# A change to a kernel

A Trainium2 kernel in raw Bass. Each change is traced through the code before it is run; then its result is given, and at the end why.

## The inputs

From the reference program:

~~~python
kernel_name = 'mk_xattn_ffn_d2_seqx_r8_6fc798'
~~~

The reference program's inputs, by name, type and shape:

~~~text
x: float32 [4, 512, 128]
ctx_1024: float32 [4, 77, 128]
mask_Bx1xSxS2_fk0: float32 [4, 1, 512, 77]
L0_xattn_Wq: float32 [128, 128]
L0_xattn_bq: float32 [128]
L0_xattn_Wk: float32 [128, 128]
L0_xattn_bk: float32 [128]
L0_xattn_Wv: float32 [128, 128]
L0_xattn_bv: float32 [128]
L0_xattn_Wo: float32 [128, 128]
L0_xattn_bo: float32 [128]
L0_ffn_wqkv: float32 [2, 128, 1536]
L0_ffn_q_scale: float32 [2, 64]
L0_ffn_k_scale: float32 [2, 64]
L0_ffn_wo: float32 [2, 512, 128]
L0_ffn_ln_g: float32 [2, 128]
L0_ffn_ln_b: float32 [2, 128]
L0_ffn_w1: float32 [2, 128, 682]
L0_ffn_b1: float32 [2, 682]
L0_ffn_w2: float32 [2, 341, 128]
L0_ffn_b2: float32 [2, 128]
L1_xattn_Wq: float32 [128, 128]
L1_xattn_bq: float32 [128]
L1_xattn_Wk: float32 [128, 128]
L1_xattn_bk: float32 [128]
L1_xattn_Wv: float32 [128, 128]
L1_xattn_bv: float32 [128]
L1_xattn_Wo: float32 [128, 128]
L1_xattn_bo: float32 [128]
L1_ffn_ln1_w: float32 [128]
L1_ffn_ln1_b: float32 [128]
L1_ffn_ln2_w: float32 [128]
L1_ffn_ln2_b: float32 [128]
L1_ffn_Wqkv: float32 [128, 384]
L1_ffn_bqkv: float32 [384]
L1_ffn_Wo: float32 [128, 128]
L1_ffn_bo: float32 [128]
L1_ffn_gate_W: float32 [128, 8]
L1_ffn_fc1_w: float32 [8, 512, 128]
L1_ffn_fc1_b: float32 [8, 512]
L1_ffn_fc2_w: float32 [8, 128, 512]
L1_ffn_fc2_b: float32 [8, 128]
~~~

## The kernel

This version passes the check below. Parts that the changes do not touch are left out, as marked.

~~~python
from contextlib import ExitStack
import concourse.bass as bass
from concourse import mybir
from concourse.alu_op_type import AluOpType as ALU
F32 = mybir.dt.float32
ACT = mybir.ActivationFunctionType
X_AXIS = mybir.AxisListType.X
P = 128
BATCH, SEQ, CTX = 4, 512, 77
STREAMS = 2
TURN, USE = 2, 3
TILES = SEQ // P
HEADS, HD = 16, 8
LAYERS, LHEADS, LHD, WIN = 2, 8, 64, 64
PAIRS = LHEADS // 2
VN = 96
VW = (LHEADS - 1) * (LHD + 1) + VN + 1
HID = 341
EXPERTS, FFN = 8, 512
FC = FFN // P
EXPERT_SLOTS = 4
TOPK = 6
HALF = SEQ // 2
SCALE = float(HD) ** -0.5
QK_SCALE = 8.0
EPS = 1e-5
NEG = -1e15
SENTINEL = -3.0e38
REPLACED = -3.3e38
WEIGHTS = (
    [("aq", P), ("ak", P), ("av", P), ("ao", 4 * P), ("abq", 1), ("abk", 1), ("abv", P), ("abo", P)]
    + [(f"{n}{l}", LHD) for l in range(LAYERS) for n in ("qs", "ks")]
# ... lines 33 to 38 left out
CONSTS = [("ident", P), ("nident", P), ("headmask", HEADS), ("ind", HEADS), ("nind", HEADS), ("local", 2 * P),
          ("causal", SEQ), ("rot", TILES * 2 * 2 * LHD), ("dft", TILES * SEQ), ("idft", TILES * SEQ)]
def columns(parts):
    at, out = 0, {}
    for name, n in parts:
        out[name] = (at, at + n)
        at += n
    return out, at
WCOL, WTOTAL = columns(WEIGHTS)
CCOL, CTOTAL = columns(CONSTS)
STAY = WCOL["qkv0"][0]
LAYER_COLS = WCOL["qkv1"][0] - STAY
PLACES = [max(LAYER_COLS, 2 * TILES * SEQ, EXPERT_SLOTS * 2 * FFN), max(LAYER_COLS, WTOTAL - WCOL["ln1w"][0])]
CAUSAL_UNITS = [(t, list(range(h, h + n))) for t, n in enumerate((4, 2, 1, 1)) for h in range(0, HEADS, n)]
LAST_UNIT = [max(u for u, (t, _) in enumerate(CAUSAL_UNITS) if t == tile) for tile in range(TILES)]
class Ring:
    def __init__(self, sem, name, banks):
        self.banks = banks
        self.full = [sem(f"{name}_full{i}") for i in range(len(banks))]
        self.free = [sem(f"{name}_free{i}") for i in range(len(banks))]
        self.at = {}
    def reused(self):
        s, n = len(self.at) % len(self.banks), len(self.at) // len(self.banks)
        return (self.free[s], n) if n else None
    def take(self, key):
        assert key not in self.at, key
        i = len(self.at)
        self.at[key] = (i % len(self.banks), i // len(self.banks))
        return self.bank(key)
    def bank(self, key):
        return self.banks[self.at[key][0]]
    def filled(self, key):
        s, n = self.at[key]
        return self.full[s], n + 1
    def emptied(self, key):
        s, n = self.at[key]
        return self.free[s], n + 1
    def fill(self, key):
        return self.full[self.at[key][0]]
    def empty(self, key):
        return self.free[self.at[key][0]]
class Marks:
    def __init__(self, sem, name, keys):
        self.sem = sem(name)
        self.n = {k: i + 1 for i, k in enumerate(keys)}
    def done(self, key):
        return self.sem, self.n[key]
NA, ND = 4 * TILES, len(CAUSAL_UNITS)
class Stream:
    def __init__(self, index, sem, sb, psum):
# ... lines 89 to 93 left out
        self.maskb = sb("maskb" + s, [P, TILES, CTX])
        normal = sb("normal" + s, [P, 2, 512])
        self.ntok = normal[:, 0, :].rearrange("p (t d) -> p t d", t=TILES)
        self.nT = normal[:, 1, :]
        self.hT = sb("hT" + s, [P, SEQ])
        self.QT = sb("QT" + s, [P, SEQ])
        self.probs = sb("probs" + s, [P, 2, 512])
        self.probsT = sb("probsT" + s, [P, 2, 512])
        region = sb("region" + s, [P, REGION])
        def part(at, *shape, rows=P):
            n = 1
            for d in shape:
                n *= d
            assert at + n <= REGION
            flat = region[0:rows, at:at + n]
            if len(shape) == 1:
                return flat
            if len(shape) == 2:
                return flat.rearrange("p (a b) -> p a b", a=shape[0])
            return flat.rearrange("p (a b c) -> p a b c", a=shape[0], b=shape[1])
        self.kTmA = part(0, HEADS, CTX)
        self.kA = part(1280, CTX)
        self.vA = part(1408, HEADS, 32)
        self.kTmD = part(0, HEADS, SEQ)
        self.vD = part(HEADS * SEQ, TILES, HEADS, 32)
        self.kD = self.nT_free = normal[:, 0, :]
        self.recip = normal[:, 0, :]
        self.oP = self.hT[:].rearrange("p (j q) -> p j q", j=4)
        kz, qz, vz = LHEADS * (WIN + SEQ), PAIRS * SEQ, TILES * VW
        self.kTz = part(0, LHEADS, WIN + SEQ)
        self.qT = part(kz, PAIRS, SEQ)
        self.oT = self.qT
        self.hidB = part(kz, 3, SEQ)
        self.vnat = part(kz + qz, TILES, VW)
        self.vmix = part(kz + qz + vz, TILES, VW)
        n = LHEADS * (LHD + 1)
        self.vnat_heads = self.vnat[:, :, 0:n].rearrange("p t (h d) -> p t h d", h=LHEADS)
        self.vmix_heads = self.vmix[:, :, 0:n].rearrange("p t (h d) -> p t h d", h=LHEADS)
        self.sq = self.probsT[:]
        self.t1 = [self.probs[:], sb("turned_qk" + s, [P, 2, 512])[:]]
        self.t2 = normal[:]
        self.o8 = normal[:, 0, :]
        self.gl = self.probs[:]
        self.p1, self.p2, self.wf, self.wx, self.of = (part(512 * i, 512) for i in range(5))
        self.kvtok = part(2560, 2 * P)
        self.ktok, self.vtok = part(2560, P), part(2560 + P, P)
        self.corr = sb("corr" + s, [HEADS, SEQ + 2])
        self.rep = sb("rep" + s, [HEADS, SEQ + 2])
        self.ew = sb("ew" + s, [HEADS, SEQ])
        self.G = sb("G" + s, [P, 4, HEADS])
        self.top = sb("top" + s, [HEADS, 24])
        self.hid = region[:, 0:2 * FC * SEQ].rearrange("p (a c n) -> p a c n", a=2, c=FC)
        self.logit = sb("logit" + s, [P, TILES, 16])
        self.lrep = sb("lrep" + s, [P, TILES, 16])
        self.gtop = sb("gtop" + s, [P, TILES, 8])
        self.gtwo = sb("gtwo" + s, [P, TILES, 8])
        self.gex = sb("gex" + s, [P, TILES, 8])
        self.gsum = sb("gsum" + s, [P, TILES])
        self.gates = sb("gates" + s, [P, TILES, 8])
        self.gT = self.QT[0:EXPERTS, :]
        self.stats = sb("stats" + s, [P, TILES, 6])
# ... lines 155 to 159 left out
        self.mx = sb("mx" + s, [P, 2, 4])
        self.nm = sb("nm" + s, [P, 2, 4])
        self.rden = sb("rden" + s, [P, 2, 4])
        self.S = Ring(sem, "scores" + s, [psum(f"psS{s}_{i}")[:] for i in range(2)])
        self.T = Ring(sem, "turned" + s, [psum("psT" + s)[:]])
        self.M = Ring(sem, "products" + s, [psum("psM" + s)[:]])
        LT = [(l, t) for l in range(LAYERS) for t in range(TILES)]
        LNS = ["A", "B", ("F", 0), ("F", 1), "C", "D0", "D1", "D2"]
        UNITS = [("A", u) for u in range(NA)] + [("B", l, u) for l in range(LAYERS) for u in range(2 * TILES)] \
            + [("D", u) for u in range(ND)]
        def marks(name, keys):
            return Marks(sem, name + s, keys)
        self.stats_ready = marks("stats_ready", LNS)
        self.rstd_ready = marks("rstd_ready", LNS)
        self.normed = marks("normed", LNS)
        self.maxima = marks("maxima", UNITS)
        self.centered = marks("centered", [("A", u) for u in range(NA)])
        self.exps = marks("exps", UNITS)
        AD = [(k, t) for k in "AD" for t in range(TILES)]
        self.reciprocals = marks("reciprocals", AD)
        self.prepared = marks("prepared", ["A kv", "D k"])
        self.masked_keys = marks("masked_keys", ["D"])
        self.cleared = marks("cleared", ["B", "D"])
        self.ones = marks("ones", ["B"])
        self.squares = marks("squares", [(l, t, j) for l, t in LT for j in range(2)])
        self.sums = marks("sums", LT)
        self.norms = marks("norms", LT)
        self.turns_added = marks("turns_added", LT)
        self.rotated = marks("rotated", LT)
        self.biased = marks("biased", ["A", ("B", 0), ("B", 1), "C", "D"])
        self.ffn_added = marks("ffn_added", ["B"])
        self.spectra = marks("spectra", ["C qk", "C vw"])
        self.peak = marks("peak", ["C", "D"])
        self.selection_exps = marks("selection_exps", ["C", "D"])
        self.selection = marks("selection", ["C", "D"])
        self.finished = marks("finished", ["D"])
        self.mask_scaled = marks("mask_scaled", ["A"])
        self.x_in = sem("x_in" + s)
        self.ctx_in = sem("ctx_in" + s)
        self.mask_in = sem("mask_in" + s)
        self.x_out = sem("x_out" + s)
REGION = LHEADS * (WIN + SEQ) + PAIRS * SEQ + 2 * TILES * VW
steps_seen = {}
def program(nc, x_dram, ctxT_dram, mask_dram, weights_dram, experts_dram, consts_dram, out_dram, last_stage="D"):
    with ExitStack() as stack:
        sems = []
        def sem(name):
            s = stack.enter_context(nc.semaphore(name))
            sems.append(s)
            return s
        def sb(name, shape):
            return stack.enter_context(nc.sbuf_tensor(name, shape, F32))
        def psum(name):
            return stack.enter_context(nc.psum_tensor(name, [P, 512], F32))
# ... lines 214 to 217 left out
        def w(name, rows=P):
            a, b = WCOL[name]
            for first, buffer in ((WCOL["ln1w"][0], place[1]), (WCOL["qkv1"][0], place[1]), (STAY, place[0]), (0, wt)):
                if a >= first:
                    return buffer[0:rows, a - first:b - first]
        def c(name, rows=P):
            a, b = CCOL[name]
            return cs[0:rows, a:b]
        ident = c("ident")
        dft, idft = (place[0][:, i * TILES * SEQ:(i + 1) * TILES * SEQ].rearrange("p (t f) -> p t f", t=TILES) for i in range(2))
        experts = place[0][:, 0:EXPERT_SLOTS * 2 * FFN].rearrange("p (s n) -> p s n", s=EXPERT_SLOTS)
        rot_base = c("rot").rearrange("p (t q a d) -> p t q a d", t=TILES, q=2, a=2)
        rot = [sb("rot", [P, TILES, 2, 2, LHD])[:], rot_base]
        streams = [Stream(i, sem, sb, psum) for i in range(STREAMS)]
        dve_chain = sem("dve_chain")
        pool_chain = sem("pool_chain")
        expert_in = [sem(f"expert_in{i}") for i in range(EXPERT_SLOTS)]
        layer_in = [sem(f"layer_in{l}") for l in range(LAYERS)]
        fourier_in = sem("fourier_in")
        causal_in = sem("causal_in")
        batch_sems = list(sems)
        weights_in = sem("weights_in")
        consts_in = sem("consts_in")
        set_up = sem("set_up")
        def alternate(engine, stream_program):
            lanes = [stream_program(st) for st in streams]
            names = [[] for _ in streams]
            while any(lane is not None for lane in lanes):
                for i in range(STREAMS):
                    if lanes[i] is None:
                        continue
                    try:
                        names[i].append(next(lanes[i]))
                    except StopIteration:
                        lanes[i] = None
            assert steps_seen.setdefault("steps", names[0]) == names[0] == names[1], engine
        with nc.Block() as block:
            @block.sync
            def _(sp):
                sp.dma_start(cs[:], consts_dram[:, 0:CCOL["dft"][0]]).then_inc(consts_in, 16)
                sp.dma_start(wt[:], weights_dram[:, 0:STAY]).then_inc(weights_in, 16)
            @block.vector
            def _(dve):
                v = nc.vector
                v.memset(mhalf[:], -0.5)
                for st in streams:
                    v.memset(st.kTz.rearrange("p a b -> p (a b)")[:, 0:1], 0.0)
                    v.memset(st.vnat.rearrange("p a b -> p (a b)"), 0.0)
                    v.memset(st.vmix.rearrange("p a b -> p (a b)"), 0.0)
                    v.memset(st.probsT[:], 0.0)
                    v.memset(st.small[:], 0.0)
                    v.memset(st.corr[:, SEQ:SEQ + 2], SENTINEL)
                    v.memset(st.top[:, 8 + TOPK:16], SENTINEL)
                    v.memset(st.logit[:, :, 8:16], SENTINEL)
                    v.memset(st.gtwo[:, :, 2:8], SENTINEL)
            @block.gpsimd
            def _(pool):
# ... lines 275 to 277 left out
                for l in range(LAYERS):
                    for j, name in enumerate(("qs", "ks")):
                        s = w(f"{name}{l}")
                        g.tensor_tensor(rot[l][:, :, j, 0, :], rot_base[:, :, j, 0, :],
                                        s[:, None, :].broadcast_to([P, TILES, LHD]), ALU.mult)
                        for o, i in ((0, 32), (32, 0)):
                            last = g.tensor_tensor(rot[l][:, :, j, 1, o:o + 32], rot_base[:, :, j, 1, o:o + 32],
                                                   s[:, None, i:i + 32].broadcast_to([P, TILES, 32]), ALU.mult)
                    last.then_inc(set_up, 1)
                    pool.wait_ge(set_up, l + 1)
        with nc.Fori(0, BATCH // STREAMS) as round_no:
            with nc.Block() as block:
                @block.tensor
                def _(pe):
                    def reuse(ring):
                        before = ring.reused()
                        if before:
                            pe.wait_ge(*before)
                    def turn(st, key, source, rows=P, cols=P, n=TILES, at=P):
                        reuse(st.T)
                        bank = st.T.take(key)
                        for i in range(n):
                            last = nc.tensor.transpose(bank[0:cols, i * at:i * at + rows], source(i), ident[0:rows, 0:rows])
                        last.then_inc(st.T.fill(key), 1)
                    def product(st, key, terms, rows=P, cols=SEQ, ring=None):
                        ring = ring or st.M
                        reuse(ring)
                        bank = ring.take(key)
                        for i, (lhsT, rhs) in enumerate(terms):
                            last = nc.tensor.matmul(bank[0:rows, 0:cols], lhsT, rhs, start=(i == 0), stop=(i == len(terms) - 1))
                        last.then_inc(ring.fill(key), 1)
                    def tokens(st, key, terms, cols=P):
                        reuse(st.M)
                        bank = st.M.take(key)
                        for t in range(TILES):
                            pairs = terms(t)
                            for i, (lhsT, rhs) in enumerate(pairs):
                                last = nc.tensor.matmul(bank[:, t * cols:(t + 1) * cols], lhsT, rhs,
                                                        start=(i == 0), stop=(i == len(pairs) - 1))
                        last.then_inc(st.M.fill(key), 1)
                    def tile(buf, t):
                        return buf[:, t * P:(t + 1) * P]
                    def stream_program(st):
# ... lines 321 to 334 left out
                        pe.wait_ge(*M.emptied("A q"))
                        pe.wait_ge(*st.prepared.done("A kv"))
                        wo = w("ao").rearrange("p (j d) -> p j d", j=4)
                        for i in range(NA + 4):
                            if TURN <= i < NA + TURN:
                                u = i - TURN
                                pe.wait_ge(*st.exps.done(("A", u)))
                                turn(st, ("A p", u), lambda n: st.probs[:, u % 2, n * CTX:(n + 1) * CTX], cols=CTX)
                            if i < NA:
                                t, g = divmod(i, 4)
                                product(st, ("A s", i), [(tile(st.QT, t), st.kTmA[:, 4 * g:4 * g + 4, :].rearrange("p h k -> p (h k)"))],
                                        cols=4 * CTX, ring=S)
                            if USE <= i < NA + USE:
# ... lines 348 to 356 left out
                                if g == 3:
                                    last.then_inc(M.fill(("A o", t)), 1)
                            if i >= 4 + USE and i % 4 == USE % 4:
                                t = (i - 4 - USE) // 4
                                pe.wait_ge(*M.emptied(("A o", t)))
# ... lines 362 to 469 left out
                        def spectrum(key, plus, minus, cols):
                            reuse(M)
                            bank = M.take(key)
                            for i in range(4):
                                f = (i % 2) * P
                                p, second = (st.p1, plus) if i < 2 else (st.p2, minus)
                                for n, rhs in enumerate((plus, second)):
                                    last = nc.tensor.matmul(bank[:, i * cols:(i + 1) * cols], p[:, n * HALF + f:n * HALF + f + P],
                                                            rhs, start=(n == 0), stop=(n == 1))
                            last.then_inc(M.fill(key), 1)
                        pe.wait_ge(*st.spectra.done("C qk"))
                        spectrum("C g", c("ind"), c("nind"), HEADS)
                        yield "C g"
                        pe.wait_ge(*M.emptied("C g"))
                        product(st, "C corr", [(st.G[:, i, :], idft[:, i, :]) for i in range(4)], rows=HEADS)
                        yield "C corr"
                        product(st, "C vf", [(st.vtok, dft[:, 0, :])])
                        yield "C vf"
                        pe.wait_ge(*st.selection.done("C"))
                        turn(st, "C w", lambda t: st.ew[:, t * P:(t + 1) * P], rows=HEADS, at=HEADS)
                        yield "C w"
                        pe.wait_ge(*T.emptied("C w"))
# ... lines 492 to 497 left out
                        product(st, "C out", [(tile(st.of, i), idft[:, i, :]) for i in range(4)])
                        yield "C out"
                        pe.wait_ge(*M.emptied("C out"))
                        tokens(st, "C wo", lambda t: [(tile(nT, t), w("co"))])
                        yield "C wo"
                        if last_stage == "C":
                            return
                        pe.wait_ge(causal_in, 16)
                        pe.wait_ge(*st.normed.done("D1"))
                        turn(st, "D n", lambda t: ntok[:, t])
                        yield "D n"
                        pe.wait_ge(*T.emptied("D n"))
                        product(st, "D k", [(w("dqkv")[:, P:2 * P], nT[:])])
                        yield "D k"
                        product(st, "D q", [(w("dqkv")[:, 0:P], nT[:])])
                        yield "D q"
                        tokens(st, "D v", lambda t: [(tile(nT, t), w("dqkv")[:, 2 * P:3 * P])])
                        yield "D v"
                        pe.wait_ge(*M.emptied("D q"))
                        pe.wait_ge(*M.emptied("D v"))
                        pe.wait_ge(*st.prepared.done("D k"))
                        pe.wait_ge(*st.masked_keys.done("D"))
                        wo = w("dwo").rearrange("p (j d) -> p j d", j=4)
                        for i in range(ND + 4):
                            if TURN <= i < ND + TURN:
                                u = i - TURN
                                t, heads = CAUSAL_UNITS[u]
                                pe.wait_ge(*st.exps.done(("D", u)))
                                turn(st, ("D p", u), lambda n: st.probs[:, u % 2, n * P:(n + 1) * P], n=len(heads) * (t + 1))
                            if i < ND:
                                t, heads = CAUSAL_UNITS[i]
                                wide = (t + 1) * P
                                reuse(S)
                                bank = S.take(("D s", i))
                                for n, h in enumerate(heads):
                                    last = nc.tensor.matmul(bank[:, n * wide:(n + 1) * wide], tile(st.QT, t), st.kTmD[:, h, 0:wide],
                                                            start=True, stop=True)
                                last.then_inc(S.fill(("D s", i)), 1)
                            if USE <= i < ND + USE:
                                u = i - USE
                                t, heads = CAUSAL_UNITS[u]
                                if u == 0 or CAUSAL_UNITS[u - 1][0] != t:
                                    reuse(M)
                                    bank_o = M.take(("D o", t))
                                pe.wait_ge(*T.emptied(("D p", u)))
                                for k in range(t + 1):
                                    for n, h in enumerate(heads):
                                        at = (n * (t + 1) + k) * P
                                        r, j = 32 * (h % 4), h // 4
                                        last = nc.tensor.matmul(bank_o[r:r + 32, j * P:(j + 1) * P], st.vD[:, k, h, :],
                                                                st.probsT[:, u % 2, at:at + P], start=(k == 0), stop=(k == t),
                                                                skip_group_check=True)
                                if LAST_UNIT[t] == u:
                                    last.then_inc(M.fill(("D o", t)), 1)
                            if i - USE - 1 in LAST_UNIT:
                                t = LAST_UNIT.index(i - USE - 1)
                                pe.wait_ge(*M.emptied(("D o", t)))
                                product(st, ("D wo", t), [(st.oP[:, j, :], wo[:, j, :]) for j in range(4)], cols=P, ring=T)
# ... lines 556 to 562 left out
                        def up(e):
                            pe.wait_ge(expert_in[e % EXPERT_SLOTS], 16 * (e // EXPERT_SLOTS + 1))
                            for n in range(FC):
                                product(st, ("D f1", e, n), [(experts[:, e % EXPERT_SLOTS, n * P:(n + 1) * P], nT[:])], ring=S)
# ... lines 567 to 585 left out
                def _(act):
                    def stream_program(st):
                        S, T, M, x, y, ntok, nT, hT = st.S, st.T, st.M, st.x, st.y, st.ntok, st.nT, st.hT
                        def turned(key):
                            act.wait_ge(*T.filled(key))
                            return T.bank(key)
                        def shift(key):
                            src = turned(key)
                            nc.scalar.activation(hT[0:64, :], src[0:64, :], ACT.Copy)
                            nc.scalar.activation(hT[64:P, 1:SEQ], src[64:P, 0:SEQ - 1], ACT.Copy).then_inc(T.empty(key), 1)
                        def turned_out(key, u, rows=P, n=512):
                            src = turned(key)
                            nc.scalar.activation(st.probsT[0:rows, u % 2, 0:n], src[0:rows, 0:n], ACT.Copy
                                                 ).then_inc(T.empty(key), 1)
# ... lines 600 to 602 left out
                        for i in range(NA + 4):
                            if TURN <= i < NA + TURN:
                                turned_out(("A p", i - TURN), i - TURN, rows=CTX)
                            if i < NA:
                                act.wait_ge(*st.centered.done(("A", i)))
                                row = st.probs[:, i % 2, 0:4 * CTX]
                                nc.scalar.activation(row, row, ACT.Exp).then_inc(st.exps.sem, 1)
                            yield ("A", i)
                        if last_stage == "A":
                            return
                        for l in range(LAYERS):
# ... lines 614 to 616 left out
                            for i in range(TILES + 1):
                                if i < TILES:
                                    for j, name in enumerate(("B q", "B k")):
                                        key = (name, l, i)
                                        act.wait_ge(*S.filled(key))
                                        if i and j == 0:
                                            act.wait_ge(*st.sums.done((l, i - 1)))
                                        nc.scalar.activation(st.sq[:, j, :], S.bank(key), ACT.Square).then_inc(st.squares.sem, 1)
# ... lines 625 to 677 left out
                        def copied(key, dst):
                            act.wait_ge(*M.filled(key))
                            nc.scalar.activation(dst, M.bank(key), ACT.Copy).then_inc(M.empty(key), 1)
# ... lines 681 to 710 left out
                        act.wait_ge(*M.filled("D k"))
                        nc.scalar.activation(st.kD, M.bank("D k"), ACT.Identity, bias=w("dbk")).then_inc(M.empty("D k"), 1)
                        yield "D q"
                        act.wait_ge(*M.filled("D q"))
# ... lines 715 to 736 left out
                        def hidden(e):
                            for n in range(FC):
                                key = ("D f1", e, n)
                                act.wait_ge(*S.filled(key))
                                nc.scalar.activation(st.hid[:, e % 2, n, :], S.bank(key), ACT.Gelu, bias=fc1b[:, e, n:n + 1]
                                                     ).then_inc(S.empty(key), 1)
# ... lines 743 to 755 left out
                def _(dve):
                    v = nc.vector
                    chained = [0]
                    def link(instruction):
                        chained[0] += 1
                        instruction.then_inc(dve_chain, 1)
                        dve.wait_ge(dve_chain, chained[0])
                    def stream_program(st):
                        S, T, M, x, y, ntok, nT, hT = st.S, st.T, st.M, st.x, st.y, st.ntok, st.nT, st.hT
                        probs, mx, nm = st.probs, st.mx, st.nm
                        def layer_norm(key, source, out):
                            for t in range(TILES):
                                last = v.bn_stats(st.stats[:, t], source(t))
                            link(last)
                            for t in range(TILES):
                                last = v.bn_aggr(st.mv[:, t], st.stats[:, t])
                            last.then_inc(st.stats_ready.sem, 1)
                            dve.wait_ge(*st.rstd_ready.done(key))
                            for t in range(TILES):
                                last = v.tensor_scalar(out[:, t], source(t), st.mv[:, t, 0:1], st.rstd[:, t:t + 1],
                                                       ALU.subtract, ALU.mult)
                            last.then_inc(st.normed.sem, 1)
                        def made(key, ring=None):
                            ring = ring or M
                            dve.wait_ge(*ring.filled(key))
                            return ring.bank(key)
                        def add_tokens(key, stream):
                            src = made(key).rearrange("p (t d) -> p t d", t=TILES)
                            v.tensor_tensor(stream[:], src, stream[:], ALU.add).then_inc(M.empty(key), 1)
                        def denominators(stage, t):
                            link(v.stream_shuffle(st.recip, made((stage + " o", t)), [HD] * 32))
                            v.reciprocal(st.recip, st.recip).then_inc(st.reciprocals.sem, 1)
                        def normalize(stage, t):
                            dve.wait_ge(*st.reciprocals.done((stage, t)))
                            if t:
                                dve.wait_ge(*T.filled((stage + " wo", t - 1)))
                            v.tensor_tensor(st.oP.rearrange("p j q -> p (j q)"), M.bank((stage + " o", t)), st.recip, ALU.mult
                                            ).then_inc(M.empty((stage + " o", t)), 1)
                        def add_tile(key, stream, t):
                            src = made(key, T)
                            v.tensor_tensor(stream[:, t], src[:, 0:P], stream[:, t], ALU.add).then_inc(T.empty(key), 1)
# ... lines 797 to 810 left out
                        dve.wait_ge(*M.emptied("A kv"))
                        v.tensor_copy(st.small[:, 5:6], st.small[:, 4:5]).then_inc(st.prepared.sem, 1)
                        yield "A q"
                        v.tensor_scalar(st.QT[:], made("A q"), w("abq"), SCALE, ALU.add, ALU.mult).then_inc(M.empty("A q"), 1)
                        dve.wait_ge(*st.mask_scaled.done("A"))
                        for i in range(NA + 4):
# ... lines 817 to 846 left out
                        for l in range(LAYERS):
# ... lines 848 to 871 left out
                            for i in range(2 * TILES + 4):
                                if i < 2 * TILES:
# ... lines 874 to 879 left out
                                    for n in range(4):
                                        last = v.tensor_tensor_reduce(
                                            probs[:, k, n * P:(n + 1) * P], S.bank(key)[:, n * P:(n + 1) * P], mask,
                                            1.0, SENTINEL, ALU.add, ALU.max, mx[:, k, n:n + 1])
                                    last.then_inc(S.empty(key), 1)
                                    dve.wait_ge(*S.emptied(key))
                                    v.tensor_scalar(nm[:, k, :], mx[:, k, :], -QK_SCALE, None, ALU.mult).then_inc(st.maxima.sem, 1)
                                if USE <= i < 2 * TILES + USE:
                                    u = i - USE
                                    t, half = divmod(u, 2)
                                    if half == 0 and t:
                                        dve.wait_ge(*T.filled(("B o", l, t - 1)))
                                    key = ("B o", l, u)
                                    src = made(key)[:, 0:4 * VN].rearrange("p (h d) -> p h d", h=4)
                                    link(v.reciprocal(st.rden[:, half, 0:4], src[:, :, LHD]))
                                    v.tensor_tensor(st.o8.rearrange("p (a h d) -> p a h d", a=2, h=4)[:, half],
                                                    src[:, :, 0:LHD], st.rden[:, half, 0:4, None].broadcast_to([P, 4, LHD]),
                                                    ALU.mult).then_inc(M.empty(key), 1)
                                yield ("B s", l, i)
                            yield ("B wo", l)
# ... lines 900 to 908 left out
                            for i in range(3):
# ... lines 910 to 912 left out
                                v.scalar_tensor_tensor(out=st.hidB[:, i, :], in0=S.bank(key), scalar=w(f"b1a{l}")[:, i:i + 1],
                                                       in1=st.gl[:, i % 2, :], op0=ALU.add, op1=ALU.mult).then_inc(S.empty(key), 1)
                                yield ("B w1", l, i)
                            dve.wait_ge(*st.biased.done(("B", l)))
# ... lines 917 to 930 left out
                        v.tensor_tensor(hT[:].rearrange("p (t d) -> p t d", t=TILES), made("C q").rearrange("p (t d) -> p t d", t=TILES),
                                        w("cbq")[:, None, :].broadcast_to([P, TILES, P]), ALU.add).then_inc(M.empty("C q"), 1)
                        yield "C qf"
                        def multiply_spectra(first, second, cd_first):
                            dve.wait_ge(*M.emptied(second))
                            psum, sbuf = made(first), st.wf
                            v.tensor_tensor(st.p1, psum, sbuf, ALU.mult)
                            ab, cd = (sbuf, psum) if cd_first else (psum, sbuf)
                            v.tensor_tensor(st.p2[:, 0:HALF], ab[:, HALF:], cd[:, 0:HALF], ALU.mult)
                            v.tensor_tensor(st.p2[:, HALF:], ab[:, 0:HALF], cd[:, HALF:], ALU.mult).then_inc(M.empty(first), 1)
                            dve.wait_ge(*M.emptied(first))
                            v.memset(st.p2[:, HALF:HALF + 1], 0.0)
                            link(v.tensor_copy(st.p2[:, 0:1], st.p1[:, HALF:HALF + 1]))
                            v.memset(st.p1[:, HALF:HALF + 1], 0.0).then_inc(st.spectra.sem, 1)
                        multiply_spectra("C qf", "C kf", False)
                        yield "C g"
                        v.tensor_copy(st.G[:], made("C g")[:, 0:4 * HEADS].rearrange("p (i h) -> p i h", i=4)
                                      ).then_inc(M.empty("C g"), 1)
                        yield "C corr"
                        top, rep, ew, corr = st.top, st.rep, st.ew, st.corr
                        v.tensor_copy(corr[:, 0:SEQ], made("C corr")[0:HEADS, :]).then_inc(M.empty("C corr"), 1)
                        dve.wait_ge(*M.emptied("C corr"))
                        link(v.max(top[:, 0:8], corr[:, 0:SEQ]))
                        v.tensor_scalar(top[:, 16:17], top[:, 0:1], -1.0, None, ALU.mult).then_inc(st.peak.sem, 1)
                        link(v.tensor_copy(top[:, 8:8 + TOPK], top[:, 0:TOPK]))
                        link(v.match_replace(rep[:], top[:, 8:16], corr[:], REPLACED))
                        link(v.tensor_tensor(rep[:, 0:SEQ], rep[:, 0:SEQ], corr[:, 0:SEQ], ALU.not_equal))
                        dve.wait_ge(*st.selection_exps.done("C"))
                        link(v.tensor_tensor(ew[:], ew[:], rep[:, 0:SEQ], ALU.mult))
                        link(v.tensor_reduce(top[:, 17:18], ew[:], X_AXIS, ALU.add))
                        link(v.reciprocal(top[:, 18:19], top[:, 17:18]))
                        v.tensor_scalar(ew[:], ew[:], top[:, 18:19], None, ALU.mult).then_inc(st.selection.sem, 1)
                        yield "C vf"
                        yield "C w"
                        yield "C wf"
                        multiply_spectra("C wf", "C vf", True)
                        yield "C of"
                        yield "C out"
                        yield "C wo"
                        dve.wait_ge(*st.biased.done("C"))
                        add_tokens("C wo", x)
                        if last_stage == "C":
                            return
                        dve.wait_ge(*M.emptied("C wo"))
                        layer_norm("D0", lambda t: x[:, t], y)
                        dve.wait_ge(*st.normed.done("D0"))
                        layer_norm("D1", lambda t: y[:, t], ntok)
                        yield "D n"
                        yield "D k"
                        dve.wait_ge(*M.emptied("D k"))
                        for h in range(HEADS // 2):
                            last = v.tensor_scalar(st.kTmD[:, h, :], st.kD, c("headmask")[:, h:h + 1], None, ALU.mult)
                        last.then_inc(st.prepared.sem, 1)
                        yield "D q"
                        yield "D v"
                        dve.wait_ge(*st.cleared.done("D"))
                        v.memset(st.vD[:, :, :, HD:HD + 1], 1.0)
                        v.tensor_tensor(st.vD[:, :, :, 0:HD], made("D v").rearrange("p (t h d) -> p t h d", t=TILES, h=HEADS),
                                        w("dbv").rearrange("p (h d) -> p h d", h=HEADS)[:, None, :, :].broadcast_to([P, TILES, HEADS, HD]),
                                        ALU.add).then_inc(M.empty("D v"), 1)
                        for i in range(ND + 4):
                            if i - USE - 1 in LAST_UNIT:
                                normalize("D", LAST_UNIT.index(i - USE - 1))
                            if i < ND:
                                t, heads = CAUSAL_UNITS[i]
                                wide = (t + 1) * P
                                key = ("D s", i)
                                k = i % 2
                                if i >= 2:
                                    dve.wait_ge(*T.filled(("D p", i - 2)))
                                dve.wait_ge(*S.filled(key))
                                mask = c("causal")[:, SEQ - wide:SEQ]
                                for n in range(len(heads)):
                                    last = v.tensor_tensor_reduce(
                                        probs[:, k, n * wide:(n + 1) * wide], S.bank(key)[:, n * wide:(n + 1) * wide], mask,
                                        1.0, SENTINEL, ALU.add, ALU.max, mx[:, k, n:n + 1])
                                last.then_inc(S.empty(key), 1)
                                dve.wait_ge(*S.emptied(key))
                                n = len(heads)
                                v.tensor_scalar(nm[:, k, 0:n], mx[:, k, 0:n], -SCALE, None, ALU.mult).then_inc(st.maxima.sem, 1)
                            if i - USE in LAST_UNIT:
                                denominators("D", LAST_UNIT.index(i - USE))
                            if i - USE - 1 in LAST_UNIT:
                                t = LAST_UNIT.index(i - USE - 1)
                                if t == 0:
                                    dve.wait_ge(*st.biased.done("D"))
# ... lines 1017 to 1028 left out
                        link(last)
                        v.tensor_tensor(gex[:], logit[:, :, 0:8], gtop[:, :, 0:1].broadcast_to([P, TILES, 8]), ALU.subtract
                                        ).then_inc(st.peak.sem, 1)
                        link(v.tensor_copy(gtwo[:, :, 0:2], gtop[:, :, 0:2]))
# ... lines 1033 to 1036 left out
                        dve.wait_ge(*st.selection_exps.done("D"))
                        link(v.tensor_tensor(gex[:], gex[:], lrep[:, :, 0:8], ALU.mult))
                        link(v.tensor_reduce(st.gsum[:], gex[:], X_AXIS, ALU.add))
                        link(v.reciprocal(st.gsum[:], st.gsum[:]))
                        v.tensor_tensor(st.gates[:], gex[:], st.gsum[:, :, None].broadcast_to([P, TILES, 8]), ALU.mult
                                        ).then_inc(st.selection.sem, 1)
                        yield "D up"
# ... lines 1044 to 1048 left out
                        for e in range(EXPERTS):
# ... lines 1050 to 1053 left out
                            for t in range(TILES):
                                last = v.scalar_tensor_tensor(out=y[:, t], in0=src[:, t * P:(t + 1) * P], scalar=st.gates[:, t, e:e + 1],
                                                              in1=y[:, t], op0=ALU.mult, op1=ALU.add)
                            last.then_inc(M.empty(key), 1)
                            yield ("D e", e)
# ... lines 1059 to 1062 left out
                def _(pool):
                    g = nc.gpsimd
                    chained = [0]
                    def link(instruction):
                        chained[0] += 1
                        instruction.then_inc(pool_chain, 1)
                        pool.wait_ge(pool_chain, chained[0])
                    def stream_program(st):
                        S, T, M, x, y = st.S, st.T, st.M, st.x, st.y
                        def rsqrt(key):
                            pool.wait_ge(*st.stats_ready.done(key))
                            link(g.tensor_scalar(st.small[:, 0:TILES], st.mv[:, :, 1], EPS, None, ALU.add))
                            g.tensor_tensor(st.rstd[:], st.small[:, 0:TILES], mhalf[:, 0:TILES], ALU.pow).then_inc(st.rstd_ready.sem, 1)
                        def add_bias(stream, name):
                            g.tensor_tensor(stream[:], stream[:], w(name)[:, None, :].broadcast_to([P, TILES, P]), ALU.add
                                            ).then_inc(st.biased.sem, 1)
                        pool.wait_ge(set_up, LAYERS)
                        pool.wait_ge(st.mask_in, 16)
                        rsqrt("A")
                        yield "A n"
                        g.tensor_scalar(st.maskb[:], st.maskb[:], NEG, None, ALU.mult).then_inc(st.mask_scaled.sem, 1)
                        pool.wait_ge(*st.normed.done("A"))
                        add_bias(x, "abo")
                        yield "A q"
                        for i in range(NA + 4):
                            if i < NA:
                                k = i % 2
                                pool.wait_ge(*st.maxima.done(("A", i)))
                                s = st.probs[:, k, 0:4 * CTX].rearrange("p (h k) -> p h k", h=4)
                                g.tensor_tensor(s, s, st.mx[:, k, :, None].broadcast_to([P, 4, CTX]), ALU.subtract
                                                ).then_inc(st.centered.sem, 1)
                            yield ("A", i)
# ... lines 1095 to 1099 left out
                        for l in range(LAYERS):
                            yield ("B y", l)
                            for i in range(TILES + 1):
                                if i < TILES:
# ... lines 1104 to 1106 left out
                                    for name in ("B q", "B k"):
                                        pool.wait_ge(*S.emptied((name, l, i)))
                                    g.tensor_tensor(st.t1[i % 2], st.t1[i % 2], st.t2, ALU.add).then_inc(st.turns_added.sem, 1)
                                yield ("B qk", l, i)
                            for i in range(2 * TILES + 4):
# ... lines 1112 to 1122 left out
                        pool.wait_ge(*M.emptied(("B w2", LAYERS - 1)))
                        g.tensor_tensor(x[:], x[:], y[:], ALU.add).then_inc(st.ffn_added.sem, 1)
                        if last_stage == "B":
                            return
                        yield "C kv"
                        rsqrt("C")
                        pool.wait_ge(*st.normed.done("C"))
                        add_bias(x, "cbo")
                        g.memset(st.vD[:], 0.0).then_inc(st.cleared.sem, 1)
                        for name in ("kf", "n", "q", "qf", "g", "corr", "vf", "w", "wf", "of", "out", "wo"):
                            yield "C " + name
                        if last_stage == "C":
                            return
                        rsqrt("D0")
                        rsqrt("D1")
                        pool.wait_ge(*st.normed.done("D1"))
                        pool.wait_ge(causal_in, 16)
                        add_bias(y, "dbo")
                        yield "D n"
                        yield "D k"
                        pool.wait_ge(*M.emptied("D k"))
                        for h in range(HEADS // 2, HEADS):
                            last = g.tensor_scalar(st.kTmD[:, h, :], st.kD, c("headmask")[:, h:h + 1], None, ALU.mult)
                        last.then_inc(st.masked_keys.sem, 1)
                        yield "D q"
                        yield "D v"
                        for i in range(ND + 4):
                            yield ("D", i)
                        rsqrt("D2")
                        for name in ("n2", "gate", "up", "g", "b2"):
                            yield "D " + name
                        for e in range(EXPERTS):
                            yield ("D e", e)
                    alternate("pool", stream_program)
                @block.sync
                def _(sp):
                    def batches(dram, st):
                        return dram.rearrange("(r s) n d -> s r n d", s=STREAMS)[st.index]
                    for st in streams:
                        here = bass.ds(round_no, 1)
                        sp.dma_start(st.x[:], batches(x_dram, st)[here, :, :].rearrange("o (t p) d -> p (o t) d", p=P)).then_inc(st.x_in, 16)
                        sp.dma_start(st.ctxT[:], batches(ctxT_dram, st)[here, :, :].rearrange("o p k -> p (o k)")).then_inc(st.ctx_in, 16)
                        sp.dma_start(st.maskb[:], batches(mask_dram, st)[here, :, :].rearrange("o (t p) k -> p (o t) k", p=P)).then_inc(st.mask_in, 16)
                    for l in range(LAYERS):
                        a = STAY + l * LAYER_COLS
# ... lines 1168 to 1204 left out
def constants():
    import numpy as np
    out = np.zeros((P, CTOTAL), np.float32)
    def put(name, value):
        a, b = CCOL[name]
        out[:, a:b] = np.asarray(value).reshape(P, b - a)
    part = np.arange(P)
    put("ident", np.eye(P))
    put("nident", -np.eye(P))
    put("headmask", part[:, None] // HD == np.arange(HEADS)[None, :])
    ind = (part[:, None] // HD == np.arange(HEADS)[None, :]) / HD
    put("ind", ind)
    put("nind", -ind)
# ... lines 1218 to 1226 left out
    freqs = np.tile(pos[:, None] * inv[None, :], (1, 2)).astype(np.float32)
    base = (half + 0.4 * LHD) / (1.4 * LHD)
    scale = np.tile(base[None, :] ** ((pos - SEQ // 2) / (WIN // 2))[:, None], (1, 2)).astype(np.float64)
# ... lines 1230 to 1244 left out
def pack_weights(a):
    import numpy as np
    out = np.zeros((P, WTOTAL), np.float32)
    def put(name, value, rows=P):
        lo, hi = WCOL[name]
        out[:rows, lo:hi] = np.asarray(value).reshape(rows, hi - lo)
    def row(v):
        return np.broadcast_to(np.asarray(v)[None, :], (P, len(v)))
    def spread(v):
        wide = np.zeros((4, 32, 4, P), np.float32)
        wide[:, :HD] = np.asarray(v).reshape(4, 4, HD, P).transpose(1, 2, 0, 3)
        return wide
# ... lines 1257 to 1299 left out
def pack_experts(fc1_w, fc2_w):
    import numpy as np
    fc1 = np.asarray(fc1_w).transpose(0, 2, 1)
    fc2 = np.asarray(fc2_w).reshape(EXPERTS, P, FC, P).transpose(0, 3, 2, 1).reshape(EXPERTS, P, FFN)
    return np.ascontiguousarray(np.concatenate([fc1, fc2], 2))
def kernel(**inputs):
# ... lines 1306 to 1317 left out
    args = [nc.dram_tensor(n, v.shape, F32, kind="ExternalInput").ap() for n, v in arrays.items()]
    args.append(nc.dram_tensor("x_result", (BATCH, SEQ, P), F32, kind="ExternalOutput").ap())
# ... lines 1320 to 1323 left out
~~~

## The check

Each version is built for the chip and then run in the instruction-level simulator with its race detector on. The run must end, and the outputs must be finite and agree with the reference within bounds. A version can fail by a data race, a semaphore race, a deadlock, NaN or inf, wrong values, a read of memory that it has not written, or a refusal by the build. The simulator fills memory that was never written with NaN and refuses most reads of bytes that still belong to an earlier tile.

## Change 1, to the kernel above

~~~diff
--- before.py
+++ after.py
@@ -8,6 +8,7 @@
 P = 128
 BATCH, SEQ, CTX = 4, 512, 77
 STREAMS = 2
+LAG = 1
 TURN, USE = 2, 3
 TILES = SEQ // P
 HEADS, HD = 16, 8
@@ -178,7 +179,7 @@
         AD = [(k, t) for k in "AD" for t in range(TILES)]
         self.reciprocals = marks("reciprocals", AD)
         self.prepared = marks("prepared", ["A kv", "D k"])
-        self.masked_keys = marks("masked_keys", ["D"])
+        self.masked_keys = marks("masked_keys", range(1, TILES))
         self.cleared = marks("cleared", ["B", "D"])
         self.ones = marks("ones", ["B"])
         self.squares = marks("squares", [(l, t, j) for l, t in LT for j in range(2)])
@@ -239,17 +240,22 @@
         weights_in = sem("weights_in")
         consts_in = sem("consts_in")
         set_up = sem("set_up")
+        def mask_keys(engine, st, t):
+            return engine.tensor_tensor(st.kTmD[:, :, t * P:(t + 1) * P], st.kD[:, None, t * P:(t + 1) * P].broadcast_to([P, HEADS, P]),
+                                        c("headmask")[:, :, None].broadcast_to([P, HEADS, P]), ALU.mult)
         def alternate(engine, stream_program):
             lanes = [stream_program(st) for st in streams]
             names = [[] for _ in streams]
+            at = 0
             while any(lane is not None for lane in lanes):
                 for i in range(STREAMS):
-                    if lanes[i] is None:
+                    if lanes[i] is None or at < i * LAG:
                         continue
                     try:
                         names[i].append(next(lanes[i]))
                     except StopIteration:
                         lanes[i] = None
+                at += 1
             assert steps_seen.setdefault("steps", names[0]) == names[0] == names[1], engine
         with nc.Block() as block:
             @block.sync
@@ -516,7 +522,6 @@
                         pe.wait_ge(*M.emptied("D q"))
                         pe.wait_ge(*M.emptied("D v"))
                         pe.wait_ge(*st.prepared.done("D k"))
-                        pe.wait_ge(*st.masked_keys.done("D"))
                         wo = w("dwo").rearrange("p (j d) -> p j d", j=4)
                         for i in range(ND + 4):
                             if TURN <= i < ND + TURN:
@@ -527,6 +532,8 @@
                             if i < ND:
                                 t, heads = CAUSAL_UNITS[i]
                                 wide = (t + 1) * P
+                                if t and i - 1 in LAST_UNIT:
+                                    pe.wait_ge(*st.masked_keys.done(t))
                                 reuse(S)
                                 bank = S.take(("D s", i))
                                 for n, h in enumerate(heads):
@@ -978,9 +985,7 @@
                         yield "D n"
                         yield "D k"
                         dve.wait_ge(*M.emptied("D k"))
-                        for h in range(HEADS // 2):
-                            last = v.tensor_scalar(st.kTmD[:, h, :], st.kD, c("headmask")[:, h:h + 1], None, ALU.mult)
-                        last.then_inc(st.prepared.sem, 1)
+                        mask_keys(v, st, 0).then_inc(st.prepared.sem, 1)
                         yield "D q"
                         yield "D v"
                         dve.wait_ge(*st.cleared.done("D"))
@@ -1141,9 +1146,8 @@
                         yield "D n"
                         yield "D k"
                         pool.wait_ge(*M.emptied("D k"))
-                        for h in range(HEADS // 2, HEADS):
-                            last = g.tensor_scalar(st.kTmD[:, h, :], st.kD, c("headmask")[:, h:h + 1], None, ALU.mult)
-                        last.then_inc(st.masked_keys.sem, 1)
+                        for t in range(1, TILES):
+                            mask_keys(g, st, t).then_inc(st.masked_keys.sem, 1)
                         yield "D q"
                         yield "D v"
                         for i in range(ND + 4):
~~~

### Trace

1. Hunks in order.
 - `LAG = 1` is a new constant.
 - `masked_keys` gets the keys `range(1, TILES)`, so the counts are {1:1, 2:2, 3:3}.
 - `mask_keys` is new: one `tensor_tensor` that reads `kD` and `headmask` and writes one 128-key tile of `kTmD` for all 16 heads.
 - `alternate` starts lane 1 one turn after lane 0.
 - PE loses `masked_keys.done("D")` before the D loop and gains `masked_keys.done(t)` at the first unit of tiles 1 to 3.
 - DVE masks tile 0 and increments `prepared`. Pool masks tiles 1, 2 and 3, with one increment each.

2. Operands. `kTmD[:, :, t*P:(t+1)*P]` is [128, 16, 128] with head step 512. `kD[:, None, ...]` broadcasts over heads, and `headmask[:, :, None]` broadcasts over keys. All are fp32 in SBUF starting at partition 0, so both engines may take them. The product per element equals the old `tensor_scalar` one. All 4 tiles × 16 heads are written: tile 0 by DVE, 1 to 3 by Pool.

3. Waits on PE. The `CAUSAL_UNITS` sizes are 4, 8, 16 and 16, so ND = 44 and `LAST_UNIT` = [3, 11, 27, 43]. The test `t and i - 1 in LAST_UNIT` is true at i = 4 (t=1, value 1), i = 12 (t=2, value 2) and i = 28 (t=3, value 3). Units 0 to 3 read `kTmD[:, h, 0:128]`, covered by `prepared`. Unit 4 reads 0:256, covered by value 1 as well. Unit 28 reads 0:512 after value 3. Reads of `kTmD` are therefore all ordered after their writes.

4. Could value 1 be met by a different increment? All three increments come from Pool, in order. Each Q7 core takes instruction N+1 only after its share of N, so the join of all cores for N precedes that for N+1. Value n means the first n masks have landed. No semaphore race arises.

5. Do the wider Pool writes hit live bytes in `region`? Pool now also writes heads 0 to 7, columns 0 to 4095, where `p1`, `p2`, `wf`, `wx`, `of` and `kvtok` (0 to 2815) lived. Pool first waits `normed.done("D1")`, which DVE gives only after `made("C wo")`. PE issued that product after `M.emptied("C out")`, so the readers of `of` and the earlier spectra are finished. `vD` starts at 8192, outside `kTmD`. This one closes.

6. Removed wait: what else did it protect? `self.kD = self.nT_free = normal[:, 0, :]` and `self.recip = normal[:, 0, :]` are the same 512 columns. DVE writes them in `denominators`: `link(v.stream_shuffle(st.recip, made((stage + " o", t)), [HD] * 32))`. For D, tile 0, this runs when `i - USE` = 3, so i = 6. Formerly PE did not begin unit 0 until every Pool read of `kD` was done. Now the masks for tiles 2 and 3 read `kD[:, 256:512]`, and PE asks for them only at i = 12 and i = 28. Does another path order them before i = 6?

7. Stream 0. The i = 6 shuffle waits `M.filled(("D o", 0))`, which PE gives in stream 0's step i = 6. With LAG = 1, PE's order is stream 0 i=5, stream 1 i=4, stream 0 i=6. At stream 1 i=4 PE waits stream 1's `masked_keys` ≥ 1. On Pool, stream 0's three masks run in one turn; stream 1's masks come in the next turn. So stream 1's first mask complete implies stream 0's three are complete, by the per-core order of step 4. PE then issues stream 0's matmul for "D o" 0, and DVE waits on it. Stream 0 is ordered, through the lag.

8. Stream 1. Its shuffle is at its own i = 6 and waits `M.filled(("D o", 0))` of stream 1. PE's waits on Pool before that are stream 0's value 1 (i=4) and stream 1's value 1 (i=4). Stream 0's i=7 precedes it and has no mask wait; stream 0's i=12 comes later. No third stream follows to supply a later Pool count. Pool's masks t=2 and t=3 for stream 1 come after the increment to 1, and only counts 2 and 3 report them.

9. Could DVE itself have waited on Pool? Its Pool waits here are `cleared.done("D")` (the memset in stage C) and `biased.done("D")`. The latter is waited after the shuffle, at i = 7, and Pool increments it before "D n", ahead of all masks. `T.filled(("D p", i - 2))`, `S.filled` and `S.emptied` come from PE and DVE. ACT's printed inputs in D are PE's. Pool, after its masks, only yields through the D loop until `rsqrt("D2")`. Some ACT and PE lines are left out (556 to 562, 715 to 736), but no Pool count between masks 1 and 3 exists other than `masked_keys`, whose keys are 1 to 3. The `pool_chain` waits are on Pool alone.

10. So Pool's reads of stream 1's `kD[:, 256:512]` for masks 2 and 3 and DVE's write of all of `recip` have no order between them. The Trainium skill's overview page says engines run independently and meet only through semaphores. Later, i = 12 and i = 28 come after the shuffle and cannot protect it.

11. Does the lag create a cycle? `at < i * LAG` skips lane 1 only at turn 0; after lane 0 ends, lane 1 continues. Every engine uses the same merged order, and rings and marks are per stream. The sync engine's later loads are left out, so their waits on both streams cannot be checked; a one-turn shift against four expert slots gives no visible cycle.

12. Weighing: arithmetic, operands and PE's key reads hold. The fault is the write-after-read on `normal[:, 0, :]` of stream 1, met in the first round at the first D denominator. A detector that judges by order should report it whether or not the timing overlaps. The forecast is a data race.

Verdict before the run: it fails with a data race (chance of passing: 8 in 100).

### Result

The version failed with a data race.

~~~text
RaceCondition: Single-core race (core 0)
WRITE(normal_1) without proper synchronization with prior op READ(normal_1) which is Pool instruction #149, but this WRITE is only synchronized with Pool instructions through #148.
Prior Instruction I-7505 :  PL TensorTensor out=[dt.float32@region_1_set+256:[[11072, 128], [512, 16], [1, 128]]] in=[dt.float32@normal_1_set+256:[[1024, 128], [0, 16], [1, 128]], dt.float32@cs_set+256:[[2096, 128], [1, 16], [0, 128]]] op=AluOpType.mult  update:S[masked_keys_1]++1
Current Instruction I-6603 : DVE StreamShuffle wait:S[products_1_full0]>=49 out=[dt.float32@normal_1_set:[[1024, 128], [1, 512]]] in=[dt.float32@psM_1_set:[[512, 128], [1, 512]]] mask=(8, 8, 8, 8, 8, 8, 8, 8, 8, 8, 8, 8, 8, 8, 8, 8, 8, 8, 8, 8, 8, 8, 8, 8, 8, 8, 8, 8, 8, 8, 8, 8)  update:S[dve_chain]++1
~~~

## Trying a fix

Step 10 found this. `normal_1_set+256` is `kD` read by mask t=2, Pool #149; the shuffle writing `recip` is ordered only through #148, mask t=1. Mask t=3 is exposed too. DVE must wait for count 3 of `masked_keys` before that write; PE's waits can stay per tile.

~~~diff
--- before.py
+++ after.py
@@ -1015,4 +1015,5 @@
                                 v.tensor_scalar(nm[:, k, 0:n], mx[:, k, 0:n], -SCALE, None, ALU.mult).then_inc(st.maxima.sem, 1)
                             if i - USE in LAST_UNIT:
+                                dve.wait_ge(*st.masked_keys.done(TILES - 1))
                                 denominators("D", LAST_UNIT.index(i - USE))
                             if i - USE - 1 in LAST_UNIT:
~~~

Count 3 comes with Pool's last read of `kD`, so every D shuffle follows all three masks, in both streams. The wait repeats harmlessly for later tiles. Pool's masks need only stage C, `normed` and the emptied "D k" bank, none of which depends on a D denominator, so no cycle should form. The remaining risk lies in unseen sync or expert lines under the one-turn lag, which the first fault may have hidden. Chance of passing: 91 in 100.

The patched version passed the check.

The pass confirms that the added wait cures the race; the patched version was not run on a chip. DVE now waits for tile 3's mask before its first D shuffle, because that shuffle writes all 512 columns; the waits for later tiles add nothing. The forecast's "need only" is false: Pool also has `pool.wait_ge(causal_in, 16)` before the masks. The line that increments `causal_in` is left out, so that no cycle runs through it rests on the passing run. The lag was not tested alone.

## Why change 1 failed

A write must be ordered after the earlier reads of the same bytes; the message states this rule. In the passing kernel, PE's `pe.wait_ge(*st.masked_keys.done("D"))` before the D loop put every Pool read of `kD` ahead of "D o".

The result on a chip could be wrong. By the Trainium skill's overview page, engines are independent and meet only through semaphores, so Pool could multiply softmax sums in as keys for tiles 2 and 3. How often the two would overlap was not run.

The trace in hindsight. Steps 6 and 8 decided it: the alias, and the count that stream 1 has behind it at its first shuffle.

Step 7 is false in "Stream 0 is ordered, through the lag." With `LAG` at 0, PE would still run stream 0 i=4, stream 1 i=4, then stream 0 i=5 and i=6. Stream 1's wait would precede stream 0's "D o" 0 all the same, so the alternation of streams orders it.

Recounted and sound: 44 units, last units 3, 11, 27 and 43, waits at 4, 12 and 28, and columns 0 to 2815.

Step 9 leaned on left-out ACT and PE lines; the message settles that doubt. Step 11's remark on expert slots rested on unseen sync lines; the patched version ran to its end with the lag in place, so no deadlock showed there.

To carry over. When a wait is removed, moved or split into partial waits, list every buffer the waited instructions read as well as write. For those bytes, under every alias and on every stream, check that later writes still follow the earlier reads and writes, and that later reads still follow the earlier writes.
